# A change to a kernel

A Trainium2 kernel in raw Bass. Each change is traced through the code before it is run; then its result is given, and at the end why.

## The inputs

From the reference program:

~~~python
kernel_name = 'mk_vit_tower_d2_tok_img768_r4_566277'
~~~

The reference program's inputs, by name, type and shape:

~~~text
x: float32 [32, 3, 96, 96]
L0_tok_W: float32 [192, 768]
L0_tok_b: float32 [192]
L0_attn_W_q: float32 [192, 192]
L0_attn_W_k: float32 [192, 192]
L0_attn_W_v: float32 [192, 192]
L0_ffn_input_ids: int32 [1, 512]
L0_ffn_gate_w: float32 [192, 8]
L0_ffn_gate_bias: float32 [8]
L0_ffn_w1: float32 [8, 192, 768]
L0_ffn_w2: float32 [8, 768, 192]
L0_ffn_w3: float32 [8, 192, 768]
L0_ffn_w1s: float32 [192, 768]
L0_ffn_w2s: float32 [768, 192]
L0_ffn_w3s: float32 [192, 768]
L1_attn_Wq: float32 [192, 192]
L1_attn_Wk: float32 [192, 192]
L1_attn_Wv: float32 [192, 192]
L1_attn_Wu: float32 [192, 192]
L1_attn_Wg: float32 [36, 192]
L1_attn_Wo: float32 [192, 192]
L1_attn_prior_mu: float32 [1, 1, 12, 16]
L1_attn_prior_log_tau: float32 [1, 1, 12, 1]
L1_ffn_shared_gate: float32 [192, 384]
L1_ffn_shared_up: float32 [192, 384]
L1_ffn_shared_down: float32 [384, 192]
L1_ffn_routed_gate: float32 [3, 192, 384]
L1_ffn_routed_up: float32 [3, 192, 384]
L1_ffn_routed_down: float32 [3, 384, 192]
L1_ffn_router_w: float32 [192, 3]
L1_ffn_routing_bias: float32 [3]
~~~

## The kernel

This version passes the check below. Parts that the changes do not touch are left out, as marked.

~~~python
from contextlib import ExitStack
import concourse.bass as bass
from concourse import mybir
F32 = mybir.dt.float32
F32R = mybir.dt.float32r
I32 = mybir.dt.int32
ALU = mybir.AluOpType
ACT = mybir.ActivationFunctionType
AX = mybir.AxisListType
IMAGES, CHANNELS, SIDE, PATCH = 32, 3, 96, 16
SEQ = (SIDE // PATCH) ** 2
TOK = IMAGES * SEQ
D = 192
P = 128
TILES = TOK // P
CH = 3
CHW = TOK // CH
PATCH_K = CHANNELS * PATCH * PATCH // P
GI = 3
GW = GI * SEQ
# ... lines 21 to 24 left out
HEADS = 12
HD = D // HEADS
# ... lines 27 to 32 left out
PICKS = 2
WT = 256
WORKS = (PICKS * TOK - E0) // WT + E0
SLOTS = WORKS * WT
FULL = -(-TOK // WT)
# ... lines 38 to 41 left out
LN_TILES = (((0, 4), (4, 7), (7, 9)),) + (((0, 3), (3, 6), (6, 9)),) * 3
LN_BANKS = (((5, 6), (7, 0), (1, 4)), ((4, 5), (4, 5), (7, 4)), ((0, 1), (6, 7), (0, 1)), ((4, 5), (4, 5), (7, 6)))
XW1 = D + 1
ZROWS = SLOTS // P // 4
SPARE = P * ZROWS
RING = (5, 6, 2)
# ... lines 48 to 53 stand in the diff
C_TRI = C_MASK + GW
C_COS = C_TRI + GW
C_SIN = C_COS + HD
C_T = C_SIN + HD
C_RT = C_T + 1
C_NRT = C_RT + 1
C_LOW = C_NRT + 1
# ... lines 61 to 64 left out
NCONST = C_WORK + WORKS
R_TOKB = 0
R_GB = R_TOKB + D
R_RB = R_GB + E0
R_MU = R_RB + E1P
R_TAU = R_MU + D
NROWS = R_TAU + HEADS
# ... lines 72 to 81 left out
OUTPUT = [(k, n, OUT_BANKS[i], next((OUT_ORDER[j] for j in range(i - 1, -1, -1) if OUT_BANKS[j] == OUT_BANKS[i]),
# ... lines 83 to 87 left out
        self.width = width
        self.fc = width // P
        self.cols = 4 * width + self.fc * D
        self.pieces = 4 + 2
MOE0, MOE1 = Moe(E0, F0), Moe(E1, F1)
class Steps:
    def __init__(self, eng, sem):
        self.eng, self.sem, self.n = eng, sem, 0
    def step(self, ins):
        ins.then_inc(self.sem, 1)
        self.n += 1
    def settle(self):
        self.eng.wait_ge(self.sem, self.n)
    def link(self, ins):
        self.step(ins)
        self.settle()
def tower(nc, patches, tokw, consts, rows, wa, l1w, wo, moe0w, moe0d, moe1w, xs, ys, out):
    xs = nc.dram_tensor("marked_rows", (SLOTS, XW1), F32, kind="Internal").ap()
    ys = ys.rearrange("w s d -> (w s) d")
    with ExitStack() as ctx:
# ... lines 108 to 118 left out
        const = sb("const", [P, NCONST])
        row = sb("row", [P, NROWS])
# ... lines 121 to 141 left out
        tau = sb("tau", [GW, HEADS])
        tmu = sb("tmu", [GW, D])
        tden = sb("tden", [GW, HEADS])
# ... lines 145 to 162 left out
        W0 = []
        with r1a:
            for b in range(2):
                W0.append(dict(
                    stage=sb(f"stage{b}", [P, 4 * F0], F32, r1a),
# ... lines 168 to 195 left out
        with r1b:
# ... lines 197 to 199 left out
            qkw = sb("qkw", [GW, 2, 2, 2, HEADS, SLOT], F32, r1b)
# ... lines 201 to 209 left out
            for b in range(2):
                W1.append(dict(
                    stage=sb(f"stage1{b}", [P, MOE1.cols], F32, r1b),
# ... lines 213 to 223 left out
        ld_stage = [sem(f"ld_stage{b}") for b in range(2)]
# ... lines 225 to 235 left out
        rt_z, rt_neg, rt_e, rt_u, rt_ln, rt_sp, rt_sc = (
            sem("rt_" + s) for s in ("z", "neg", "e", "u", "ln", "sp", "sc"))
# ... lines 238 to 240 left out
        ld_w2 = [sem(f"ld_w2{b}") for b in range(2)]
        ld_x = [sem(f"ld_x{b}") for b in range(4)]
        marked, copied, numbered = sem("marked"), sem("copied"), sem("numbered")
        st_y = [sem(f"st_y{b}") for b in range(2)]
# ... lines 245 to 250 left out
        (l1_proj, l1_out, l1_chain, l1_read, l1_s, l1_ex, l1_eg, l1_tau, l1_zero) = (
            sem("l1_" + s) for s in ("proj", "out", "chain", "read", "s", "ex", "eg", "tau", "zero"))
# ... lines 253 to 270 left out
        PBLK = [(2 * j, min(2 * j + 2, TILES)) for j in range(5)]
        @block.sync
        def _(sp):
            sp.dma_start(tokw_sb[:], tokw).then_inc(ld_tokw, 16)
            for j, (t0, t1) in enumerate(PBLK):
                a, b = t0 * P * PATCH_K, t1 * P * PATCH_K
                sp.dma_start(patch[:, a:b], patches[:, a:b]).then_inc(ld_patch[j], 16)
                if j == 0:
                    sp.dma_start(row[:], rows).then_inc(ld_row, 16)
                    sp.dma_start(const[:], consts).then_inc(ld_const, 16)
            sp.dma_start(W0[0]["stage"][:, 0:2 * NWA], wa).then_inc(ld_stage[0], 16)
            sp.dma_start(W0[1]["stage"][:, 0:2 * QKVG], l1w).then_inc(ld_stage[1], 16)
            sp.dma_start(wo_sb[:], wo).then_inc(ld_wo, 16)
            S = moe_sems[0]
            sp.wait_ge(split_lo, 2)
            sp.dma_start(W0[0]["stage"][:], moe0w[0]).then_inc(ld_stage[0], 16)
            sp.dma_start(W0[0]["down"].rearrange("p a b -> p (a b)"), moe0d[0]).then_inc(ld_w2[0], 16)
            sp.wait_ge(zero_set, 2)
            xz = xs.rearrange("(p j) d -> p (j d)", p=P)
            for j in range(4):
                sp.dma_start(xz[:, j * ZROWS * XW1:(j + 1) * ZROWS * XW1],
                             zero[:].rearrange("p r d -> p (r d)")).then_inc(zeroed, 16)
            sp.wait_ge(split_lo, 4)
            sp.wait_ge(r_eid, 1)
            experts = {}
# ... lines 296 to 307 stand in the diff
                if n > 4:
                    sp.wait_ge(x_T, n - 4)
                    sp.wait_ge(st_y[n % 2], 16 * (n - 4 + n % 2))
                rows = xs[(n - 1) * WT:n * WT, :].rearrange("(a p) d -> p a d", p=P)
                sp.dma_start(XR[n % 4][:, :, 0:D], rows[:, :, 0:D]).then_inc(ld_x[n % 4], 16)
                sp.dma_start(XR[n % 4][:, :, D:256 + 1], rows[:, :, P:XW1]).then_inc(ld_x[n % 4], 16)
            load_weights(1)
            load_down(1)
            load_weights(2)
            sp.wait_ge(scattered, 16 * PICKS * TILES)
            load_rows(1)
            load_rows(2)
# ... lines 320 to 328 stand in the diff
                for j in range(PICKS):
                    a = SPARE + j * TOK + c * CHW
                    sp.dma_start(G[:, 3 * c:3 * c + 3, j, :], ys[a:a + CHW, :].rearrange(
                        "(t p) d -> p t d", p=P)).then_inc(ld_g[c], 16)
            sp.wait_ge(ln_var, 3 * CH)
            for n in range(MOE1.works):
                if n >= 2:
                    sp.wait_ge(moe_sems[1]["w_lo"], MOE1.pieces * (n - 1))
                sp.dma_start(W1[n % 2]["stage"][:], moe1w[n]).then_inc(ld_stage1[n % 2], 16)
            last = (MOE1.works - 1) * TILES
            for c in range(CH):
                sp.wait_ge(moe_sems[1]["acc_done"], last + 3 * (c + 1))
                sp.dma_start(out.rearrange("(t p) d -> p t d", p=P)[:, 3 * c:3 * c + 3, :],
                             H[:, 3 * c:3 * c + 3, :]).then_inc(stored, 16)
            sp.wait_ge(stored, 16 * CH)
        def moe_pe(pe, m, W, A, S, n, odd, first, between={}):
            FC = m.fc
            def gate_up(c):
                if first:
                    pe.wait_ge(ln_lo, 20 + 2 * c)
                if c == 0:
                    pe.wait_ge(S["w_lo"], n * m.pieces + m.pieces)
                for fc in range(FC):
                    par = ((3 * odd + c) * FC + fc) % 2
                    if not (first and c == 0 and fc < 2):
                        pe.wait_ge(S["h_ready"], n * (3 * FC) + (c * FC + fc - 1))
# ... lines 355 to 360 left out
                    last.then_inc(S["gu_ready"], 1)
            def down(nn, o, c):
                q = (o * 3 + c) % 2
                pe.wait_ge(S["hl_ready"], nn * (3 * FC) + (c + 1) * FC)
                for t in range(3):
                    d = 9 * nn + 3 * c + t
                    if d >= 4:
                        pe.wait_ge(S["acc_done"], d - 3)
# ... lines 369 to 381 left out
                    last.then_inc(S["down_ready"], 1)
# ... lines 383 to 416 left out
        def moe_weights_act(act, m, W, S, L, n, odd, i, used, n_pairs):
            if i == 0:
                act.wait_ge(L[odd], n_pairs)
                if used is not None:
                    act.wait_ge(S["down_ready"], used)
            src, hi = split_hi_piece(m, W, odd, i)
            nc.scalar.activation(hi, src, ACT.Copy).then_inc(S["w_hi"], 1)
        def moe_weights_pool(pool, m, W, S, n, odd, pieces=None):
            for i in range(m.pieces) if pieces is None else pieces:
                if i or n:
                    pool.wait_ge(S["w_lo"], n * m.pieces + i)
                pool.wait_ge(S["w_hi"], n * m.pieces + (i + 1))
                src, hi, dst = split_lo_piece(m, W, odd, i)
                nc.gpsimd.tensor_tensor(dst, src, hi.bitcast(F32), ALU.subtract).then_inc(S["w_lo"], 1)
        def moe_act(act, m, W, A, S, L, n, odd, first, last, n_pairs, between={}):
            FC = m.fc
            for c in range(CH):
                for fc in range(FC):
                    par = ((3 * odd + c) * FC + fc) % 2
                    k1 = c * FC + fc + 1
                    act.wait_ge(S["gu_ready"], n * (3 * FC) + k1)
                    if not (first and k1 <= 2):
                        act.wait_ge(S["h_ready"], n * (3 * FC) + (k1 - 2))
                    nc.scalar.activation(A["s"][par][:], bank[par][:, 0:CHW], ACT.Silu).then_inc(S["silu_ready"], 1)
# ... lines 441 to 445 left out
                    if not last and 0 <= i < m.pieces:
                        used = n * 9 if not first else None
                        moe_weights_act(act, m, W, S, L, n + 1, 1 - odd, i, used, n_pairs)
        def moe_high(act, m, A, S, n, odd, k):
# ... lines 450 to 452 left out
            act.wait_ge(S["h_ready"], n * (3 * FC) + (k + 1))
# ... lines 454 to 461 left out
        def moe_acc(dve, m, S, n, c, weight):
            for t in range(3):
                tile = 3 * c + t
                dve.wait_ge(S["down_ready"], n * 9 + (tile + 1))
                if weight is None:
                    nc.vector.tensor_tensor(H[:, tile, :], bank[4 + (9 * n + tile) % 4][:, 0:D], H[:, tile, :],
                                            ALU.add).then_inc(S["acc_done"], 1)
                else:
                    dve.wait_ge(S["acc_done"], n * 9 + (tile - 8))
                    nc.vector.scalar_tensor_tensor(
                        out=H[:, tile, :], in0=bank[4 + (9 * n + tile) % 4][:, 0:D], scalar=weight(tile),
                        in1=H[:, tile, :], op0=ALU.mult, op1=ALU.add).then_inc(S["acc_done"], 1)
        def moe_dve(dve, m, A, S, n, odd, first, weight, before, between={}):
            FC = m.fc
            for c in range(CH):
                for fc in range(FC):
                    par = ((3 * odd + c) * FC + fc) % 2
                    k1 = c * FC + fc + 1
                    dve.wait_ge(S["gu_ready"], n * (3 * FC) + k1)
                    dve.wait_ge(S["silu_ready"], n * (3 * FC) + k1)
                    if not (first and k1 <= 2):
                        dve.wait_ge(S["hl_ready"], n * (3 * FC) + (k1 - 2))
                    nc.vector.tensor_tensor(A["hf"][par][:], bank[2 + par][:, 0:CHW], A["s"][par][:],
                                            ALU.mult).then_inc(S["h_ready"], 1)
                    if not (first and k1 == 1):
                        moe_low(dve, m, A, S, n, odd, k1 - 2)
                    if k1 in between:
                        between[k1]()
                if c == 0 and not first:
                    moe_acc(dve, m, S, n - 1, 2, before)
                elif c > 0:
# ... lines 493 to 498 stand in the diff
                xc = slice(c * CHW, (c + 1) * CHW)
                xpart = [X01h[:, xc], X01h[:, xc], X01l[:, xc], X2h[:, xc], X2l[:, xc]]
            else:
                h, l = XWh[n], XWl[n]
                xpart = [h[:, 0:WT], h[:, 0:WT], l[:, 0:WT], h[:, WT:2 * WT], l[:, WT:2 * WT]]
            return list(zip(xpart, ws))
        def gate_bank(fc, routed):
# ... lines 506 to 539 stand in the diff
                    if isinstance(n, int) and n == 1:
# ... lines 541 to 549 stand in the diff
        def e_rows(pe, n, at, loaded):
            pe.wait_ge(ld_x[at], loaded)
            if isinstance(n, int) and n == 1:
                pe.wait_ge(S0["acc_done"], 3)
            else:
                pe.wait_ge(x_lo, n - 1)
            for half in range(2):
                for t in range(WT // P):
# ... lines 558 to 568 stand in the diff
                                 ACT.Copy).then_inc(S0["w_hi"], 1)
        def e_split_low(engine, eng, n, par):
            for i in range(4):
                eng.wait_ge(S0["w_hi"], n * 4 + (i + 1))
                if i or not isinstance(n, int) or n:
                    eng.wait_ge(S0["w_lo"], n * 4 + i)
                mat, two = i // 2, i % 2
                src = W0[par]["stage"][:, (2 * mat + two) * F0:(2 * mat + two + 1) * F0]
                if two:
                    dst = W0[par]["t"][64:P, mat, :]
                    ins = engine.tensor_tensor(dst, src[64:P], dst.bitcast(F32), ALU.subtract)
                else:
# ... lines 581 to 592 stand in the diff
                    e_split_act(act, *following[:2], fc, *following[2:])
                if fc in between:
                    between[fc]()
            if rows is not None:
                e_rows_high(act, *rows)
        def e_rows_high(act, n, par, used):
            act.wait_ge(x_T, n)
# ... lines 600 to 623 stand in the diff
                e_rows_low(dve, *rows)
            if before is not None:
                before()
        def e_rows_low(dve, n, par):
# ... lines 628 to 636 stand in the diff
            if sent is not None:
                dve.wait_ge(st_y[par], sent)
            for t in range(WT // P):
                dve.wait_ge(S0["down_ready"], n * 2 + (8 + t))
                nc.vector.tensor_copy(YO[par][:, t, :], bank[e_bank(t)][:, 0:D]).then_inc(y_done, 1)
        @block.tensor
        def _(pe):
            def transposes(k, c):
# ... lines 645 to 647 left out
                t0, t1 = LN_TILES[k][c]
# ... lines 649 to 653 left out
            def embed(j, tiles):
                t0, t1 = PBLK[j]
# ... lines 656 to 766 left out
            e_gate_up(pe, 0, 0, 0, 0, range(1, 2))
# ... lines 768 to 774 left out
            router(3 * D, E0, range(6, 9), rt_z)
            e_gate_up(pe, 0, 0, 0, 0, range(2, FC0))
            pe.wait_ge(r_sel, 1)
            nc.tensor.matmul(bank[7][:, 0:(TILES + 1) * E0], const[:, C_ONE:C_ONE + P], selsum[:], start=True,
# ... lines 779 to 801 stand in the diff
            e_pe(4, 0, (1, 64), 32)
            with pe.Fori(0, (WORKS - 8) // 4, 1) as i:
                e_pe(i * 4 + 5, 1, (2, i * 32 + 64), i * 32 + 48)
                e_pe(i * 4 + 6, 0, (3, i * 32 + 64), i * 32 + 48)
                e_pe(i * 4 + 7, 1, (0, i * 32 + 64), i * 32 + 64)
                e_pe(i * 4 + 8, 0, (1, i * 32 + 96), i * 32 + 64)
# ... lines 808 to 814 stand in the diff
            def chain(i):
                kind, j = CHAIN[i]
# ... lines 817 to 822 stand in the diff
                    for g in range(g0, g1):
                        last = nc.tensor.matmul(bank[b][0:GW, (g - g0) * D:(g - g0 + 1) * D], tri,
                                                QK[:, g, 2 * D:3 * D], start=True, stop=True)
                    last.then_inc(l1_chain, 1)
# ... lines 827 to 847 left out
            for g in range(GROUPS):
# ... lines 849 to 853 left out
                pe.wait_ge(ln_lo, 12 + 2 * -(-min((g + 1) * GW, TOK) // CHW) if g != 6 else 18)
# ... lines 855 to 899 left out
            def head_out(i):
                kind, n, b, used = OUTPUT[i]
                if i == 0:
                    pe.wait_ge(l1_read, len(CHAIN))
                if used is not None:
                    pe.wait_ge({"t": l1_oTc, "f": l1_h}[used[0]], used[1] + 1)
# ... lines 906 to 951 left out
            for n in range(MOE1.works):
                down = moe_pe(pe, MOE1, W1, A1, S1, n, n % 2, n == 0,
# ... lines 954 to 956 left out
        def _(act):
# ... lines 958 to 961 left out
            def high(k, c):
                act.wait_ge(ln_xt, 3 * k + c + 1)
                t0, t1 = LN_TILES[k][c]
                for x, b in zip((X01h, X2h), LN_BANKS[k][c]):
                    nc.scalar.activation(x[:, t0 * P:t1 * P], bank[b][:, 0:(t1 - t0) * P], ACT.Copy).then_inc(ln_hi, 1)
            def split_weights(s, wh, w2, n):
                act.wait_ge(ld_stage[s], 16)
                nc.scalar.activation(wh[:], W0[s]["stage"][:, 0:n], ACT.Copy).then_inc(split_hi, 1)
                nc.scalar.activation(w2[:], W0[s]["stage"][:, n:2 * n], ACT.Copy).then_inc(split_hi, 1)
# ... lines 971 to 983 left out
            def exponents(b):
                g0, g1 = BATCHES[b]
                act.wait_ge(a0_shift, b + 1)
                nc.scalar.activation(Pm[:, g0:g1, :], Pm[:, g0:g1, :], ACT.Exp,
                                     scale=float(D) ** -0.5).then_inc(a0_exp, 1)
# ... lines 989 to 1013 left out
            for i in range(4):
                projected_qk(1, i)
            turned_out(0)
# ... lines 1017 to 1022 stand in the diff
                e_split_act(act, 0, 0, i, 32, None)
            for i in range(2):
                projected_v(1, i)
            exponents(2)
# ... lines 1027 to 1030 left out
            e_split_act(act, 0, 0, 3, 32, None)
# ... lines 1032 to 1038 left out
            def softplus():
                high(1, 2)
                for c in range(CH):
                    t0, t1 = LN_TILES[1][c]
                    act.wait_ge(ln_y, 3 + c + 1)
                    nc.scalar.activation(Y2[:, t0:t1, 0:D], Y[:, t0:t1, 0:D], ACT.Copy).then_inc(copied, 1)
                act.wait_ge(rt_neg, 1)
                nc.scalar.activation(rt[1][:], rt[1][:], ACT.Exp).then_inc(rt_e, 1)
                act.wait_ge(rt_u, 1)
                nc.scalar.activation(rt[3][:], rt[2][:], ACT.Ln).then_inc(rt_ln, 1)
# ... lines 1049 to 1072 stand in the diff
                    nc.scalar.activation(QK[:, g, half * L1H:(half + 1) * L1H],
                                         bank[(2 * g + half) % 6][0:GW, 0:L1H], ACT.Copy).then_inc(l1_out, 1)
            def exps(b):
                g0, g1 = BATCHES[b]
                act.wait_ge(l1_out, 2 * g1)
                nc.scalar.activation(EG[:, g0:g1, :], QK[:, g0:g1, 4 * D:QKVG], ACT.Exp, scale=-1.0).then_inc(l1_eg, 1)
                act.wait_ge(l1_read, CHAIN.index(("st", b)) + 1)
                cols = slice(g0 * GW, g1 * GW)
                nc.scalar.activation(sT[:, cols], sT[:, cols], ACT.Exp).then_inc(l1_ex, 1)
# ... lines 1082 to 1193 left out
        def _(pool):
# ... lines 1195 to 1201 left out
            for s, (st, wh, wl, w2, n) in enumerate(((0, WAh, WAl, WA2, NWA), (1, L1h, L1l, L12, QKVG))):
                stage = W0[st]["stage"]
                pool.wait_ge(split_hi, 2 * s + 1)
                pool.wait_ge(*((split_lo, 2 * s) if s else (pads, 4)))
                nc.gpsimd.tensor_tensor(wl[:], stage[:, 0:n], wh[:].bitcast(F32), ALU.subtract).then_inc(split_lo, 1)
# ... lines 1207 to 1214 left out
            pool.wait_ge(S0["w_lo"], 4)
# ... lines 1216 to 1221 left out
            for t in range(TILES):
                for j, rows in enumerate((Y, Y2)):
                    nc.gpsimd.indirect_dma_start(
                        out=xs, out_offset=bass.IndirectOffsetOnAxis(ap=idx[:, j, t:t + 1], axis=0),
                        in_=rows[:, t, 0:XW1], in_offset=None).then_inc(scattered, 16)
            pool.wait_ge(scattered, 16 * PICKS * TILES)
            e_split_low(nc.gpsimd, pool, 2, 0)
            def send_home(n):
                pool.wait_ge(x_T, n)
                for t in range(WT // P):
                    pool.wait_ge(y_done, n * 2 + (t - 1))
                    nc.gpsimd.indirect_dma_start(
                        out=ys, out_offset=bass.IndirectOffsetOnAxis(ap=XR[n % 4][:, t, 256:257].bitcast(I32), axis=0),
                        in_=YO[n % 2][:, t, :], in_offset=None).then_inc(st_y[n % 2], 16)
            for n in range(3, WORKS + 1):
                if n > 4:
                    pool.wait_ge(st_y[n % 2], 16 * (n - 4 + n % 2))
                e_split_low(nc.gpsimd, pool, n, n % 2)
# ... lines 1240 to 1249 stand in the diff
                g0, g1 = PAIRS[j]
                n, hh = g1 - g0, HD // 2
                pool.wait_ge(l1_out, 2 * g1)
                src = QK[:, g0:g1, 0:2 * D].rearrange("p g (h d) -> p g h d", d=HD)
                B4 = rotB[j % 2][:, 0:n, :].rearrange("p g (h d) -> p g h d", d=HD)
                for i in range(2):
                    a, b = i * hh, (1 - i) * hh
                    table = const[0:GW, C_SIN + a:C_SIN + a + hh].unsqueeze(1).unsqueeze(1)
                    nc.gpsimd.tensor_tensor(B4[:, :, :, a:a + hh], src[:, :, :, b:b + hh],
                                            table.to_broadcast([GW, n, 2 * HEADS, hh]), ALU.mult).then_inc(l1_rb, 1)
# ... lines 1260 to 1276 left out
            def head_norm(b, ready, factor, op, done):
                g0, g1 = BATCHES[b]
                pool.wait_ge(ready, b + 1)
# ... lines 1280 to 1292 left out
            for g in range(GROUPS):
# ... lines 1294 to 1307 left out
                pool.wait_ge(S1["w_lo"], i + 1)
# ... lines 1309 to 1313 left out
        def _(dve):
            own = Steps(dve, dve_step)
            def statistics(k, c):
                t0, t1 = LN_TILES[k][c]
# ... lines 1318 to 1323 left out
                nc.vector.tensor_scalar(ve[:, t0:t1], mv[:, t0:t1, 1], EPS, None, ALU.add).then_inc(ln_var, 1)
            def normal(k, c):
                t0, t1 = LN_TILES[k][c]
# ... lines 1327 to 1332 left out
                nc.vector.tensor_copy(Y[:, t0:t1, D:256], Y[:, t0:t1, P:D]).then_inc(ln_y, 1)
            def low(k, c):
                t0, t1 = LN_TILES[k][c]
                for i, (xl, xh) in enumerate(((X01l, X01h), (X2l, X2h))):
                    dve.wait_ge(ln_hi, 6 * k + 2 * c + i + 1)
                    nc.vector.tensor_tensor(xl[:, t0 * P:t1 * P], bank[LN_BANKS[k][c][i]][:, 0:(t1 - t0) * P],
                                            xh[:, t0 * P:t1 * P].bitcast(F32), ALU.subtract).then_inc(ln_lo, 1)
# ... lines 1340 to 1352 left out
            def share(sc, E, comb_out, clip):
# ... lines 1354 to 1359 left out
                own.link(nc.vector.reciprocal(rsum[1][:], rsum[0][:]))
                own.link(nc.vector.tensor_tensor(comb_out, rnk.rearrange("p (t e) -> p t e", e=E),
                                                 rsum[1][:].unsqueeze(2).to_broadcast([P, TILES, E]), ALU.mult))
            def pair(b, t0, t1):
                return bank[b][:, 0:(t1 - t0) * D].rearrange("p (t d) -> p t d", d=D)
            dve.wait_ge(ld_const, 16)
            counts = const[:, C_WORK:C_WORK + WORKS]
            own.link(nc.vector.tensor_reduce(lane[:, 0:1], const[:, C_BEFORE:C_BEFORE + P], AX.X, ALU.add))
            own.link(nc.vector.tensor_scalar(lane[:, 1:2], lane[:, 0:1], -1.0, float(P - 1), ALU.mult, ALU.add))
            nc.vector.tensor_scalar(token[:], counts[:, 0:TILES], float(P), lane[:, 1:2], ALU.mult,
                                    ALU.add).then_inc(numbered, 1)
            own.link(nc.vector.tensor_scalar(lane[:, 0:1], lane[:, 1:2], float(ZROWS), None, ALU.mult))
# ... lines 1372 to 1377 stand in the diff
                own.step(nc.vector.tensor_tensor(H[:, t0:t1, :], pair(j, t0, t1), bias.to_broadcast([P, t1 - t0, D]),
                                                 ALU.add))
            def shift(b):
                g0, g1 = BATCHES[b]
# ... lines 1382 to 1384 left out
                own.link(nc.vector.tensor_tensor(
                    pm, bank[S_BANK[b]][0:GW, 0:n * GW].rearrange("p (g q) -> p g q", q=GW),
                    amask.unsqueeze(1).to_broadcast([GW, n, GW]), ALU.add))
# ... lines 1388 to 1390 left out
            def divide(b):
# ... lines 1392 to 1397 left out
                nc.vector.tensor_tensor(pm, pm, rr[:, g0:g1].unsqueeze(2).to_broadcast([GW, n, GW]),
                                        ALU.mult).then_inc(a0_p, 1)
            def attended(b):
                for i in range(2 * b, 2 * b + 2):
                    t0, t1, at = BACK[i]
# ... lines 1403 to 1464 left out
            def choose():
# ... lines 1466 to 1468 left out
                for t in range(TILES):
                    ins = nc.vector.tensor_tensor(selsum[:, (t + 1) * E0:(t + 2) * E0], selsum[:, t * E0:(t + 1) * E0],
# ... lines 1471 to 1501 left out
            def experts():
# ... lines 1503 to 1508 left out
                nc.vector.tensor_scalar(eid[:], eidf[:], 1.0, float(E0), ALU.add, ALU.min).then_inc(r_eid, 1)
# ... lines 1510 to 1516 left out
            for fc in range(2):
                e_clip(dve, 0, fc, CHW)
                e_product(dve, 0, 0, fc, CHW)
# ... lines 1520 to 1523 left out
            e_product(dve, 0, 0, 2, CHW)
            e_clip(dve, 0, 4, CHW)
            bases()
            slots()
            e_product(dve, 0, 0, 3, CHW)
            e_clip(dve, 0, 5, CHW)
# ... lines 1530 to 1565 stand in the diff
                    for t in range(3 * c, 3 * c + 3):
                        own.step(nc.vector.scalar_tensor_tensor(
                            out=H[:, t, :], in0=G[:, t, j, :], scalar=wpick[:, j, t:t + 1], in1=H[:, t, :],
                            op0=ALU.mult, op1=ALU.add))
                    own.settle()
# ... lines 1571 to 1576 stand in the diff
            normal(2, 1)
            mixture(2)
            low(2, 1)
            statistics(2, 2)
            normal(2, 2)
            low(2, 2)
            def gw(ap):
                return ap.rearrange("p g (h d) -> p g h d", d=HD)
            def chain(i):
# ... lines 1586 to 1590 left out
                if kind == "us":
# ... lines 1592 to 1598 left out
                    nc.vector.tensor_tensor(ES[:, g0:g1, HEADS:2 * HEADS], UB[:, g0:g1],
                                            tden[:].unsqueeze(1).to_broadcast([GW, n, HEADS]),
                                            ALU.mult).then_inc(l1_s, 1)
                elif kind == "st":
# ... lines 1603 to 1605 left out
                    nc.vector.tensor_tensor(
                        sT[:, g0 * GW:g1 * GW].rearrange("p (i s) -> p i s", s=SEQ), src,
                        m.unsqueeze(2).to_broadcast([HEADS, n * GI, SEQ]), ALU.subtract).then_inc(l1_read, 1)
# ... lines 1609 to 1611 left out
                else:
# ... lines 1613 to 1624 left out
                    nc.vector.tensor_tensor(ga, cum[:, :, HEADS:2 * HEADS], be, ALU.mult).then_inc(l1_read, 1)
# ... lines 1626 to 1628 left out
            def cosines(j):
# ... lines 1630 to 1633 left out
                nc.vector.tensor_tensor(gw(rotA[j % 2][:, 0:n, :]), gw(QK[:, g0:g1, 0:2 * D]),
                                        table.to_broadcast([GW, n, 2 * HEADS, HD]), ALU.mult).then_inc(l1_ra, 1)
# ... lines 1636 to 1640 left out
            def widen_queries(j):
# ... lines 1642 to 1652 left out
                nc.vector.tensor_tensor(CK[o][:, 1, 0:n, :], ES[:, g0:g1, HEADS:2 * HEADS],
                                        rn[o][:, 0:n, HEADS:2 * HEADS], ALU.mult).then_inc(l1_ck, 1)
# ... lines 1655 to 1662 left out
                for i in range(3):
                    ins = nc.vector.tensor_tensor(
# ... lines 1665 to 1670 left out
            def masks(g):
                if g >= 2:
                    dve.wait_ge(l1_O, g - 1)
                for k in range(3):
                    dve.wait_ge(l1_A, 3 * g + k + 1)
                    nc.vector.tensor_tensor(
                        AT[g % 2][:, 4 * k:4 * k + 4, :], bank[3 + k][0:GW, 0:4 * GW].rearrange(
                            "p (h q) -> p h q", q=GW),
                        tri.unsqueeze(1).to_broadcast([GW, 4, GW]), ALU.mult).then_inc(l1_Am, 1)
            def head_means(b):
# ... lines 1681 to 1683 left out
                nc.vector.tensor_scalar(HM[:, g0:g1], HM[:, g0:g1], 1.0 / HD, None, ALU.mult).then_inc(l1_mu, 1)
# ... lines 1685 to 1690 left out
            def head_factors(b):
                g0, g1 = BATCHES[b]
                dve.wait_ge(l1_std, b + 1)
                nc.vector.reciprocal(HR[:, g0:g1], HV[:, g0:g1]).then_inc(l1_hr, 1)
# ... lines 1695 to 1748 left out
            def router1():
# ... lines 1750 to 1752 left out
                nc.vector.tensor_tensor(
                    z3.rearrange("p (t e) -> p t e", e=E1),
                    bank[7][:, 0:TILES * E1P].rearrange("p (t e) -> p t e", e=E1P)[:, :, 0:E1],
                    row[:, R_RB:R_RB + E1].unsqueeze(1).to_broadcast([P, TILES, E1]), ALU.add).then_inc(rt1_b, 1)
# ... lines 1757 to 1772 left out
def kernel(**inputs):
# ... lines 1774 to 1779 left out
    side = SIDE // PATCH
# ... lines 1781 to 1805 left out
    rows = np.broadcast_to(vec[None, :], (P, NROWS))
# ... lines 1807 to 1825 left out
    xs = nc.dram_tensor("slots_in", (SLOTS, D), F32, kind="Internal").ap()
# ... lines 1827 to 1830 left out
~~~

## The check

Each version is built for the chip and then run in the instruction-level simulator with its race detector on. The run must end, and the outputs must be finite and agree with the reference within bounds. A version can fail by a data race, a semaphore race, a deadlock, NaN or inf, wrong values, a read of memory that it has not written, or a refusal by the build. The simulator fills memory that was never written with NaN and refuses most reads of bytes that still belong to an earlier tile.

## Change 1, to the kernel above

~~~diff
--- before.py
+++ after.py
@@ -48,6 +48,10 @@
 S_BANK, PT_BANK, PV_BANK = (3, 7, 0), (1, 1, 0), ((3, 4), (7, 1), (2, 6))
 SHARED_AT = ((4, 0), (4, 1), (5, 0), (5, 1), (6, 0), (6, 1), (4, 0), (4, 1), (5, 0))
 SHARED_ADD = ((0, 2, 4), (2, 4, 5), (4, 6, 6), (6, 8, 4), (8, 9, 5))
+TAIL = WORKS + 1
+TAIL_AT = ((6, 0), (6, 1), (7, 0))
+TAIL_ADD = ((6, 8, 6), (8, 9, 7))
+AHEAD = 2
 BACK = ((0, 2, 3), (2, 3, 4), (3, 5, 7), (5, 6, 1), (6, 8, 6), (8, 9, 3))
 C_ID = 0
 C_MASK = C_ID + P
@@ -296,12 +300,18 @@
             def load_weights(n):
                 if n >= 2:
                     sp.wait_ge(S["w_lo"], 4 * (n - 1))
+                if n == TAIL:
+                    sp.dma_start(W0[n % 2]["stage"][:], moe0w[0]).then_inc(ld_stage[n % 2], 16)
+                    return
                 experts[n] = sp.value_load(eid[0:1, n - 1:n], min_val=1, max_val=E0)
                 sp.dma_start(W0[n % 2]["stage"][:], moe0w[bass.ds(experts[n], 1)].rearrange(
                     "e p c -> (e p) c")).then_inc(ld_stage[n % 2], 16)
             def load_down(n):
                 if n >= 2:
                     sp.wait_ge(S["down_ready"], 9 + 2 * (n - 2))
+                if n == TAIL:
+                    sp.dma_start(W0[n % 2]["down"].rearrange("p a b -> p (a b)"), moe0d[0]).then_inc(ld_w2[n % 2], 16)
+                    return
                 sp.dma_start(W0[n % 2]["down"].rearrange("p a b -> p (a b)"), moe0d[bass.ds(
                     experts[n], 1)].rearrange("e p c -> (e p) c")).then_inc(ld_w2[n % 2], 16)
             def load_rows(n):
@@ -320,9 +330,9 @@
             for n in range(2, WORKS + 1):
                 if n > 2:
                     load_rows(n)
-                if n < WORKS:
-                    load_weights(n + 1)
+                load_weights(n + 1)
                 load_down(n)
+            load_down(TAIL)
             for par in range(2):
                 sp.wait_ge(st_y[par], 16 * WORKS)
             for c in range(CH):
@@ -493,6 +503,10 @@
                     moe_acc(dve, m, S, n, c - 1, weight)
         FC0 = MOE0.fc
         S0, S1 = moe_sems
+        def units(n):
+            return (n + 1) * FC0 + AHEAD
+        TAIL_U = units(TAIL) - AHEAD
+        TAIL_D = 9 + 2 * WORKS
         def e_operands(n, c, w, cols):
             ws = [w["h"][cols], w["l"][cols], w["h"][cols], w["t"][cols], w["t"][cols]]
             if c is not None:
@@ -506,34 +520,34 @@
             return (0, 1, 7)[fc % 3] if routed else fc % 2
         def e_silu(fc, width, routed):
             return bank[gate_bank(fc, True)][:, 0:width] if routed else A0["s"][fc % 2][:, 0:width]
-        def e_gate_up(pe, q, n, par, c, units=range(MOE0.fc)):
+        def e_gate_up(pe, u, n, par, c, these=range(MOE0.fc)):
             width = WT if c is None else CHW
-            if units[0] == 0:
+            if these[0] == 0 or n == TAIL:
                 if c is None:
                     pe.wait_ge(x_lo, n)
                 pe.wait_ge(S0["w_lo"], n * 4 + 4)
-            for fc in units:
+            for fc in these:
                 if c is not None or (isinstance(n, int) and n == 1 and fc < 2):
-                    if not (isinstance(q, int) and q == 0 and fc < 2):
-                        pe.wait_ge(S0["silu_ready"], q * FC0 + (fc - 1))
+                    if not (isinstance(u, int) and u == 0 and fc < 2):
+                        pe.wait_ge(S0["silu_ready"], u + (fc - 1))
                 elif not (isinstance(n, int) and n == 1 and fc == 2):
-                    pe.wait_ge(S0["h_ready"], q * FC0 + (fc - 2))
-                if not (isinstance(q, int) and q == 0 and fc < 2):
-                    pe.wait_ge(S0["clip_ready"], q * FC0 + (fc - 1))
+                    pe.wait_ge(S0["h_ready"], u + (fc - 2))
+                if not (isinstance(u, int) and u == 0 and fc < 2):
+                    pe.wait_ge(S0["clip_ready"], u + (fc - 1))
                 for mat in range(2):
                     for i, (x, w) in enumerate(e_operands(par, c, W0[par], (slice(0, P), mat,
                                                                             slice(fc * P, fc * P + P)))):
                         b = 2 + fc % 2 if mat else gate_bank(fc, c is None)
                         last = nc.tensor.matmul(bank[b][:, 0:width], w, x, start=(i == 0), stop=(i == 4))
                 last.then_inc(S0["gu_ready"], 1)
-        def e_down(pe, q, qpar, n, par, shared, loaded):
-            pe.wait_ge(S0["h_ready"], q * FC0 + FC0)
+        def e_down(pe, u, qpar, n, par, shared, loaded, these=range(MOE0.fc)):
+            pe.wait_ge(S0["h_ready"], u + these[-1] + 1)
             pe.wait_ge(ld_w2[par], loaded)
             for t in range(3 if shared else 2):
                 if shared:
-                    at, side = SHARED_AT[3 * q + t]
+                    at, side = TAIL_AT[t] if n == TAIL else SHARED_AT[u // FC0 * 3 + t]
                     dst = bank[at][:, side * D:(side + 1) * D]
-                    if q == 2 and side == 0:
+                    if u == 2 * FC0 and side == 0:
                         pe.wait_ge(S0["acc_done"], at - 3)
                 else:
                     dst = bank[e_bank(t)][:, 0:D]
@@ -541,9 +555,9 @@
                         pe.wait_ge(S0["acc_done"], len(SHARED_ADD))
                     else:
                         pe.wait_ge(y_done, n * 2 + (t - 3))
-                for fc in range(FC0):
+                for fc in these:
                     last = nc.tensor.matmul(dst, A0["h"][qpar][:, fc, t * P:(t + 1) * P], W0[par]["down"][:, fc, :],
-                                            start=(fc == 0), stop=(fc == FC0 - 1))
+                                            start=(fc == these[0]), stop=(fc == these[-1]))
                 last.then_inc(S0["down_ready"], 1)
         def e_bank(t):
             return 4 + (1 + t) % 2
@@ -558,11 +572,11 @@
                     last = nc.tensor.transpose(bank[6][:, half * WT + t * P:half * WT + (t + 1) * P],
                                                XR[at][:, t, half * P:(half + 1) * P], ident)
             last.then_inc(x_T, 1)
-        def e_split_act(act, n, par, i, staged, q):
+        def e_split_act(act, n, par, i, staged, used):
             if i == 0:
                 act.wait_ge(ld_stage[par], staged)
-                if q is not None:
-                    act.wait_ge(S0["gu_ready"], q * FC0)
+                if used is not None:
+                    act.wait_ge(S0["gu_ready"], used)
             mat, two = i // 2, i % 2
             nc.scalar.activation(W0[par]["t" if two else "h"][:, mat, :],
                                  W0[par]["stage"][:, (2 * mat + two) * F0:(2 * mat + two + 1) * F0],
@@ -581,12 +595,12 @@
                     ins = engine.tensor_tensor(W0[par]["l"][:, mat, :], src, W0[par]["h"][:, mat, :].bitcast(F32),
                                                ALU.subtract)
                 ins.then_inc(S0["w_lo"], 1)
-        def e_act(act, q, width, following, rows, between={}):
+        def e_act(act, u, width, following, rows, between={}, these=range(MOE0.fc)):
             routed = width == WT
-            for fc in range(FC0):
-                act.wait_ge(S0["gu_ready"], q * FC0 + (fc + 1))
-                if not routed and not (isinstance(q, int) and q == 0 and fc < 2):
-                    act.wait_ge(S0["h_ready"], q * FC0 + (fc - 1))
+            for fc in these:
+                act.wait_ge(S0["gu_ready"], u + (fc + 1))
+                if not routed and not (isinstance(u, int) and u == 0 and fc < 2):
+                    act.wait_ge(S0["h_ready"], u + (fc - 1))
                 nc.scalar.activation(e_silu(fc, width, routed), bank[gate_bank(fc, routed)][:, 0:width],
                                      ACT.Silu).then_inc(S0["silu_ready"], 1)
                 if following is not None and fc < 4:
@@ -600,24 +614,24 @@
             if used is not None:
                 act.wait_ge(S0["gu_ready"], used)
             nc.scalar.activation(XWh[par][:], bank[6][:], ACT.Copy).then_inc(x_hi, 1)
-        def e_clip(dve, q, fc, width):
-            dve.wait_ge(S0["gu_ready"], q * FC0 + (fc + 1))
-            if width == CHW and not (q == 0 and fc < 2):
-                dve.wait_ge(S0["h_ready"], q * FC0 + (fc - 1))
+        def e_clip(dve, u, fc, width):
+            dve.wait_ge(S0["gu_ready"], u + (fc + 1))
+            if width == CHW and not (u == 0 and fc < 2):
+                dve.wait_ge(S0["h_ready"], u + (fc - 1))
             nc.vector.tensor_scalar(A0["t"][fc % 2][:, 0:width], bank[2 + fc % 2][:, 0:width], LIMIT, -LIMIT,
                                     ALU.min, ALU.max).then_inc(S0["clip_ready"], 1)
-        def e_product(dve, q, qpar, fc, width):
-            dve.wait_ge(S0["silu_ready"], q * FC0 + (fc + 1))
-            dve.wait_ge(S0["clip_ready"], q * FC0 + (fc + 1))
+        def e_product(dve, u, qpar, fc, width):
+            dve.wait_ge(S0["silu_ready"], u + (fc + 1))
+            dve.wait_ge(S0["clip_ready"], u + (fc + 1))
             nc.vector.scalar_tensor_tensor(out=A0["h"][qpar][:, fc, 0:width], in0=e_silu(fc, width, width == WT),
                                            scalar=SILU_LIMIT, in1=A0["t"][fc % 2][:, 0:width], op0=ALU.min,
                                            op1=ALU.mult).then_inc(S0["h_ready"], 1)
-        def e_dve(dve, q, qpar, width, freed, rows, before, between={}):
+        def e_dve(dve, u, qpar, width, freed, rows, before, between={}, these=range(MOE0.fc)):
             if freed is not None:
                 dve.wait_ge(S0["down_ready"], freed)
-            for fc in range(FC0):
-                e_clip(dve, q, fc, width)
-                e_product(dve, q, qpar, fc, width)
+            for fc in these:
+                e_clip(dve, u, fc, width)
+                e_product(dve, u, qpar, fc, width)
                 if fc in between:
                     between[fc]()
             if rows is not None:
@@ -628,9 +642,8 @@
             dve.wait_ge(x_hi, n)
             nc.vector.tensor_tensor(XWl[par][:], bank[6][:], XWh[par][:].bitcast(F32),
                                     ALU.subtract).then_inc(x_lo, 1)
-        def e_acc(dve, i):
-            t0, t1, at = SHARED_ADD[i]
-            dve.wait_ge(S0["down_ready"], t1)
+        def e_acc(dve, t0, t1, at, ready):
+            dve.wait_ge(S0["down_ready"], ready)
             nc.vector.tensor_tensor(H[:, t0:t1, :], bank[at][:, 0:(t1 - t0) * D].rearrange("p (t d) -> p t d", d=D),
                                     H[:, t0:t1, :], ALU.add).then_inc(S0["acc_done"], 1)
         def e_copy(dve, n, par, sent):
@@ -779,23 +792,23 @@
                              stop=False)
             nc.tensor.matmul(bank[7][:, 0:TILES * E0], const[:, C_BEFORE:C_BEFORE + P], sel[:], start=False,
                              stop=True).then_inc(r_pos, 1)
-            e_gate_up(pe, 1, 0, 0, 1)
+            e_gate_up(pe, FC0, 0, 0, 1)
             e_down(pe, 0, 0, 0, 0, True, 16)
-            e_down(pe, 1, 1, 0, 0, True, 16)
-            e_gate_up(pe, 2, 0, 0, 2)
+            e_down(pe, FC0, 1, 0, 0, True, 16)
+            e_gate_up(pe, 2 * FC0, 0, 0, 2, range(AHEAD))
             e_rows(pe, 1, 1, 32)
-            e_down(pe, 2, 0, 0, 0, True, 16)
+            e_down(pe, 2 * FC0, 0, 0, 0, True, 16, range(AHEAD))
             def e_pe(n, par, rows, w2_loaded):
                 if isinstance(n, int) and n == 1:
-                    e_gate_up(pe, n + 2, n, par, None, range(3))
+                    e_gate_up(pe, units(n), n, par, None, range(3))
                     e_rows(pe, n + 1, *rows)
-                    e_gate_up(pe, n + 2, n, par, None, range(3, FC0))
+                    e_gate_up(pe, units(n), n, par, None, range(3, FC0))
                 else:
-                    e_gate_up(pe, n + 2, n, par, None)
+                    e_gate_up(pe, units(n), n, par, None)
                     if rows is not None:
                         e_rows(pe, n + 1, *rows)
                 if w2_loaded is not None:
-                    e_down(pe, n + 1, 1 - par, n - 1, 1 - par, False, w2_loaded)
+                    e_down(pe, units(n - 1), 1 - par, n - 1, 1 - par, False, w2_loaded)
             e_pe(1, 1, (2, 32), None)
             e_pe(2, 0, (3, 32), 16)
             e_pe(3, 1, (0, 32), 32)
@@ -808,7 +821,9 @@
             for n in range(WORKS - 3, WORKS):
                 e_pe(n, n % 2, ((n + 1) % 4, 32 * ((n + 4) // 4)), 8 * n + 8 * (n % 2))
             e_pe(WORKS, 0, None, 8 * WORKS)
-            e_down(pe, WORKS + 2, 0, WORKS, 0, False, 8 * WORKS + 16)
+            e_down(pe, units(WORKS), 0, WORKS, 0, False, 8 * WORKS + 16)
+            e_gate_up(pe, TAIL_U, TAIL, 1, 2, range(AHEAD, FC0))
+            e_down(pe, TAIL_U, 1, TAIL, 1, True, 8 * WORKS + 16, range(AHEAD, FC0))
             transposes(2, 0)
             pe.wait_ge(split_lo, 4)
             l13 = (L1h, L1l, L12)
@@ -817,6 +832,8 @@
                 b = CHAIN_BANK[i]
                 if i >= 2:
                     pe.wait_ge(l1_read, i - 1 if i < CHAIN_AT[-1] else i)
+                else:
+                    pe.wait_ge(S0["acc_done"], len(SHARED_ADD) + len(TAIL_ADD))
                 if kind == "us":
                     g0, g1 = PAIRS[j]
                     pe.wait_ge(l1_out, 2 * g1)
@@ -1017,6 +1034,8 @@
             e_split_act(act, 0, 0, 0, 32, None)
             mixed_out(0)
             exponents(1)
+            act.wait_ge(l1_tau, 1)
+            nc.scalar.activation(tau[:], tau[:], ACT.Exp).then_inc(l1_tau, 1)
             for i in range(4):
                 projected_qk(2, i)
             for i in range(1, 3):
@@ -1049,24 +1068,26 @@
                 act.wait_ge(rt_sp, 1)
                 nc.scalar.activation(rt[4][:], rt[3][:], ACT.Sqrt).then_inc(rt_sc, 1)
             e_act(act, 0, CHW, None, None, {1: softplus})
-            e_act(act, 1, CHW, None, None)
+            e_act(act, FC0, CHW, None, None)
             for i in range(4):
                 e_split_act(act, 1, 1, i, 32, None)
-            e_act(act, 2, CHW, None, None)
+            e_act(act, 2 * FC0, CHW, None, None, these=range(AHEAD))
             for i in range(4):
-                e_split_act(act, 2, 0, i, 48, 3)
+                e_split_act(act, 2, 0, i, 48, 2 * FC0 + AHEAD)
             e_rows_high(act, 1, 1, None)
-            e_act(act, 3, WT, None, None, {3: lambda: e_rows_high(act, 2, 0, None)})
-            e_act(act, 4, WT, (3, 1, 48, 4), (3, 1, 24))
-            e_act(act, 5, WT, (4, 0, 64, 5), (4, 0, 30))
-            e_act(act, 6, WT, (5, 1, 64, 6), (5, 1, 36))
+            e_act(act, units(1), WT, None, None, {3: lambda: e_rows_high(act, 2, 0, None)})
+            e_act(act, units(2), WT, (3, 1, 48, units(2)), (3, 1, units(2)))
+            e_act(act, units(3), WT, (4, 0, 64, units(3)), (4, 0, units(3)))
+            e_act(act, units(4), WT, (5, 1, 64, units(4)), (5, 1, units(4)))
             with act.Fori(0, (WORKS - 6) // 2, 1) as i:
-                e_act(act, i * 2 + 7, WT, (i * 2 + 6, 0, i * 16 + 80, i * 2 + 7), (i * 2 + 6, 0, i * 12 + 42))
-                e_act(act, i * 2 + 8, WT, (i * 2 + 7, 1, i * 16 + 80, i * 2 + 8), (i * 2 + 7, 1, i * 12 + 48))
-            e_act(act, WORKS + 1, WT, (WORKS, 0, 8 * WORKS + 32, WORKS + 1), (WORKS, 0, FC0 * (WORKS + 1)))
-            e_act(act, WORKS + 2, WT, None, None)
-            act.wait_ge(l1_tau, 1)
-            nc.scalar.activation(tau[:], tau[:], ACT.Exp).then_inc(l1_tau, 1)
+                e_act(act, i * 12 + units(5), WT, (i * 2 + 6, 0, i * 16 + 80, i * 12 + units(5)),
+                      (i * 2 + 6, 0, i * 12 + units(5)))
+                e_act(act, i * 12 + units(6), WT, (i * 2 + 7, 1, i * 16 + 80, i * 12 + units(6)),
+                      (i * 2 + 7, 1, i * 12 + units(6)))
+            e_act(act, units(WORKS - 1), WT, (WORKS, 0, 8 * WORKS + 32, units(WORKS - 1)),
+                  (WORKS, 0, units(WORKS - 1)))
+            e_act(act, units(WORKS), WT, (TAIL, 1, 8 * WORKS + 32, units(WORKS)), None)
+            e_act(act, TAIL_U, CHW, None, None, these=range(AHEAD, FC0))
             def project(g):
                 act.wait_ge(l1_proj, g + 1)
                 for half in range(2):
@@ -1240,10 +1261,16 @@
                 pool.wait_ge(S0["w_lo"], 4 * n + 4)
                 if n > 3:
                     send_home(n - 3)
-            for n in range(WORKS - 2, WORKS + 1):
-                send_home(n)
+            pool.wait_ge(S0["w_lo"], 4 * WORKS + 4)
+            send_home(WORKS - 2)
+            pool.wait_ge(st_y[0], 16 * (WORKS - 2))
+            e_split_low(nc.gpsimd, pool, TAIL, 1)
+            pool.wait_ge(S0["w_lo"], 4 * TAIL + 4)
+            send_home(WORKS - 1)
+            send_home(WORKS)
             for par in range(2):
                 pool.wait_ge(st_y[par], 16 * WORKS)
+            pool.wait_ge(S0["down_ready"], TAIL_D + 3)
             nc.gpsimd.memset(qkw[:].rearrange("p a b c h d -> p (a b c h) d")[:, :, 3 * HD:SLOT], 0.0).then_inc(l1_zero, 1)
             pool.wait_ge(l1_zero, 1)
             def rotate(j):
@@ -1372,6 +1399,16 @@
             nc.vector.tensor_scalar(spare[:], counts[:, 0:ZROWS], lane[:, 0:1], None, ALU.add).then_inc(numbered, 1)
             dve.wait_ge(ld_row, 16)
             bias = row[:, R_TOKB:R_TOKB + D].unsqueeze(1)
+            nc.vector.tensor_scalar(tau[:], row[0:GW, R_TAU:R_TAU + HEADS], -50.0, 30.0, ALU.max,
+                                    ALU.min).then_inc(l1_tau, 1)
+            def prior():
+                dve.wait_ge(l1_tau, 2)
+                own.step(nc.vector.tensor_tensor(tmu[:].rearrange("p (h d) -> p h d", d=HD),
+                                                 row[0:GW, R_MU:R_MU + D].rearrange("p (h d) -> p h d", d=HD),
+                                                 tau[:].unsqueeze(2).to_broadcast([GW, HEADS, HD]), ALU.mult))
+                own.link(nc.vector.tensor_scalar(tden[:], tau[:], const[0:GW, C_T:C_T + 1], None, ALU.add))
+                own.link(nc.vector.reciprocal(tau[:], tden[:]))
+                own.link(nc.vector.tensor_scalar(tden[:], tau[:], -1.0 / float(HD) ** 0.5, None, ALU.mult))
             def embedded(j):
                 t0, t1 = PBLK[j]
                 dve.wait_ge(tok_done, j + 1)
@@ -1530,36 +1567,29 @@
             e_product(dve, 0, 0, 4, CHW)
             experts()
             e_product(dve, 0, 0, 5, CHW)
-            e_dve(dve, 1, 1, CHW, None, None, None)
+            e_dve(dve, FC0, 1, CHW, None, None, None)
             e_split_low(nc.vector, dve, 1, 1)
-            for i in range(3):
-                e_acc(dve, i)
-            e_dve(dve, 2, 0, CHW, 3, None, None)
-            e_rows_low(dve, 1, 1)
-            for i in range(3, 5):
-                e_acc(dve, i)
-            e_dve(dve, 3, 1, WT, 6, None, None, {3: lambda: e_rows_low(dve, 2, 0)})
-            e_dve(dve, 4, 0, WT, 9, (3, 1), lambda: e_copy(dve, 1, 1, None))
-            e_dve(dve, 5, 1, WT, 11, (4, 0), lambda: e_copy(dve, 2, 0, None))
-            e_dve(dve, 6, 0, WT, 13, (5, 1), lambda: e_copy(dve, 3, 1, 32))
-            with dve.Fori(0, (WORKS - 6) // 2, 1) as i:
-                e_dve(dve, i * 2 + 7, 1, WT, i * 4 + 15, (i * 2 + 6, 0), lambda: e_copy(dve, i * 2 + 4, 0, i * 32 + 32))
-                e_dve(dve, i * 2 + 8, 0, WT, i * 4 + 17, (i * 2 + 7, 1), lambda: e_copy(dve, i * 2 + 5, 1, i * 32 + 64))
-            e_dve(dve, WORKS + 1, 1, WT, 2 * WORKS + 3, (WORKS, 0), lambda: e_copy(dve, WORKS - 2, 0, 16 * WORKS - 64))
-            e_dve(dve, WORKS + 2, 0, WT, 2 * WORKS + 5, None, lambda: e_copy(dve, WORKS - 1, 1, 16 * WORKS - 32))
-            e_copy(dve, WORKS, 0, 16 * WORKS - 32)
-            t_col, inv_t, neg_inv_t = (const[0:GW, c:c + 1] for c in (C_T, C_RT, C_NRT))
-            nc.vector.tensor_scalar(tau[:], row[0:GW, R_TAU:R_TAU + HEADS], -50.0, 30.0, ALU.max,
-                                    ALU.min).then_inc(l1_tau, 1)
-            dve.wait_ge(l1_tau, 2)
-            own.step(nc.vector.tensor_tensor(tmu[:].rearrange("p (h d) -> p h d", d=HD),
-                                             row[0:GW, R_MU:R_MU + D].rearrange("p (h d) -> p h d", d=HD),
-                                             tau[:].unsqueeze(2).to_broadcast([GW, HEADS, HD]), ALU.mult))
-            own.link(nc.vector.tensor_scalar(tden[:], tau[:], t_col, None, ALU.add))
-            own.link(nc.vector.reciprocal(tau[:], tden[:]))
-            own.link(nc.vector.tensor_scalar(tden[:], tau[:], -1.0 / float(HD) ** 0.5, None, ALU.mult))
+            prior()
             share(sc, E0, comb[:], True)
             weights()
+            for t0, t1, at in SHARED_ADD[0:3]:
+                e_acc(dve, t0, t1, at, t1)
+            e_dve(dve, 2 * FC0, 0, CHW, 3, None, None, these=range(AHEAD))
+            e_rows_low(dve, 1, 1)
+            for t0, t1, at in SHARED_ADD[3:5]:
+                e_acc(dve, t0, t1, at, t1)
+            e_dve(dve, units(1), 1, WT, 6, None, None, {3: lambda: e_rows_low(dve, 2, 0)})
+            e_dve(dve, units(2), 0, WT, 9, (3, 1), lambda: e_copy(dve, 1, 1, None))
+            e_dve(dve, units(3), 1, WT, 11, (4, 0), lambda: e_copy(dve, 2, 0, None))
+            e_dve(dve, units(4), 0, WT, 13, (5, 1), lambda: e_copy(dve, 3, 1, 32))
+            with dve.Fori(0, (WORKS - 6) // 2, 1) as i:
+                e_dve(dve, i * 12 + units(5), 1, WT, i * 4 + 15, (i * 2 + 6, 0), lambda: e_copy(dve, i * 2 + 4, 0, i * 32 + 32))
+                e_dve(dve, i * 12 + units(6), 0, WT, i * 4 + 17, (i * 2 + 7, 1), lambda: e_copy(dve, i * 2 + 5, 1, i * 32 + 64))
+            e_dve(dve, units(WORKS - 1), 1, WT, 2 * WORKS + 3, (WORKS, 0), lambda: e_copy(dve, WORKS - 2, 0, 16 * WORKS - 64))
+            e_dve(dve, units(WORKS), 0, WT, 2 * WORKS + 5, None, lambda: e_copy(dve, WORKS - 1, 1, 16 * WORKS - 32))
+            e_copy(dve, WORKS, 0, 16 * WORKS - 32)
+            e_dve(dve, TAIL_U, 1, CHW, 2 * WORKS + 7, None, None, these=range(AHEAD, FC0))
+            t_col, inv_t, neg_inv_t = (const[0:GW, c:c + 1] for c in (C_T, C_RT, C_NRT))
             def mixture(c):
                 dve.wait_ge(ld_g[c], 16 * PICKS)
                 for j in range(PICKS):
@@ -1571,6 +1601,9 @@
             mixture(0)
             statistics(2, 0)
             normal(2, 0)
+            for t0, t1, at in TAIL_ADD:
+                e_acc(dve, t0, t1, at, TAIL_D + t1 - 6)
+            dve.wait_ge(S0["acc_done"], len(SHARED_ADD) + len(TAIL_ADD))
             mixture(1)
             low(2, 0)
             statistics(2, 1)
~~~

### Trace

1. The hunks in order:
 - Constants: `TAIL = WORKS + 1`, `TAIL_AT` (banks 6, 6, 7), `TAIL_ADD`, `AHEAD = 2`.
 - sync: `load_weights` and `load_down` gain a TAIL branch (expert 0 into `W0[1]`); the loop also calls `load_weights` for TAIL, and `load_down(TAIL)` follows the loop.
 - Helpers: work index `q` becomes unit base `u`; `these` selects units; `units(n) = (n+1)*FC0 + AHEAD`.
 - `e_acc` takes explicit arguments.
 - PE: chunk 2 does units 0 and 1 early and the rest after work WORKS; `chain` gains an `acc_done` wait.
 - ACT: `tau` Exp moved early; TAIL split added after the last work's.
 - Pool: TAIL low split among the last `send_home` calls; `down_ready` wait before the `qkw` memset.
 - DVE: `prior`, `share`, `weights` moved early; tail units and `TAIL_ADD` added.

2. Unit arithmetic. The old `i * 12 + 42` against one work per `FC0` gives FC0 = 6. Chunks 0 and 1 make 12 units and chunk 2 adds 2, so 14 = `units(1)`. Work n ends at `units(n)+6 = units(n+1)`. After WORKS (W) the count is 6W+14. `TAIL_U` = 6W+12 and the first tail unit is fc=2, so fc=2 waits for `gu_ready >= 6W+15`, exactly its own increment. It agrees.

3. Does the gate bank rotation survive the short chunk? Work 1 has u=14: fc=0 waits `silu_ready >= 13`, the read of bank 0 by chunk 2 fc=0; fc=1 waits 14, bank 1. `clip_ready` 13 and 14 cover banks 2 and 3, as AHEAD is even. Work 1 fc=3 waits `h_ready >= 15`, its own fc=0 in bank 0. Work 2 fc=0 waits h >= u-2 = 18, work 1 fc=3 in bank 0. The middle trips repeat this.

4. Tail fc=2 writes bank 0, where work W's fc=3 holds an in-place silu that `e_product` reads. Besides `w_lo`, its own waits are only `silu_ready` and `clip_ready` at 6W+13. Is the product read done? The preceding `e_down(pe, units(WORKS), ...)` waits `h_ready >= 6W+14` on the same queue. That closes banks 0, 1 and 7.

5. Tail scratch. ACT fc=4 waits `h_ready >= 6W+15`, the product of tail fc=2, before reusing `s[0]`; `e_clip` uses the same figure for `t`. Tail products go to `h[1]` with freed `2 * WORKS + 7` = 9+2(W-1), the downs of work W-1, the last reader. Chunk 2's two units in `h[0]` are freed at 3 and read by downs 7 to 9; work 2 waits 9.

6. Weight staging. The alternating buffers require even WORKS; the existing parity of the final calls agrees. `ld_stage[1]` gets l1w (16), W/2 works (16+8W), then TAIL: 8W+32, the value in the split. The TAIL load waits `w_lo >= 4W`, when W-1 has left that stage. `ld_w2[1]` reaches 8W, then 8W+16, as `e_down` asks. `load_down(TAIL)` waits `down_ready >= 2W+7`, the last use of `W0[1]["down"]`. The split overwrites `h`/`t` after `gu_ready >= units(W)`, the end of W-1's gate work. Work 2's split of `W0[0]` waits 14, after both early units.

7. Register-valued indices: `these[0] == 0 or n == TAIL` short-circuits in the `Fori` calls, because `these` starts at 0. The `n == TAIL` in `e_down` is evaluated only for shared calls with Python integers. `u // FC0 * 3 + t` with u=12 gives 6, 7, 8, correct for `SHARED_AT`.

8. Deadlock through Pool? Pool sends W-2, waits `st_y[0] >= 16*(W-2)` (works 2..W-2 of even parity, 32 each: 16(W-2)), then the TAIL split needs ACT during work W. Work W's DVE side needs `st_y[1]` at 16W-32, meaning works to W-3, already sent; `e_copy(WORKS)` needs `st_y[0]` 16W-32, sent before the split. PE's down of W needs `y_done` for W-1, which needs no later send. Sync reaches the TAIL load after `load_rows(W)`, and `load_down(W)` afterwards waits only on earlier downs. No cycle.

9. Banks 6 and 7. Tail downs write bank 6: its last readers are the XW copies of work W, closed by `x_lo >= W` before work W's gate matmuls. Bank 7 is closed in step 4. Halves (6,0) and (6,1) are sequential complete groups; the Trainium skill's PSUM page says the first matmul clears bits, not data. `e_acc` reads bank 6 at TAIL_D+2 and bank 7 at TAIL_D+3, both halves done. Bank 5 and 4 copies of work W are not touched. Later `transposes(2, 1)` writes 6 and 7; `normal(2, 1)` is on DVE behind the `acc_done` wait of 7, though the wait inside `transposes` is left out. `chain` i<2 has its own wait.

10. Same-engine reads of H: the tail add reads tiles 6 to 8 written by shared adds 4 and 5. PE waited `acc_done >= 5` before work 1's downs, and DVE waited on later downs, so the order is carried. `mixture(1)` and `(2)` follow the wait for 7; `mixture(0)` touches tiles 0 to 2 only, disjoint from the tail tiles. Values: units 0,1 plus 2..5 sum to the full expert 0 for chunk 2.

11. Early `tau`: DVE writes it after `ld_row`; ACT waits `l1_tau` 1 and makes it 2; `prior` waits 2. `C_T` comes from const behind `ld_const`. `tmu`'s read of `tau` is settled by the following link before reciprocal overwrites it. `tau`, `tmu` and `tden` are plain `sb` tensors, not in r1a or r1b. `share` needs `rt_sc`, produced by `softplus` in ACT's first pass. `weights` is left out.

12. Overlaid memory. r1b seems to share space with r1a. Pool's `qkw` memset waits TAIL_D+3. ACT's QK writes follow PE projections issued after the tail; the TensorE page states matmuls complete in order. `moe1w` loads wait `ln_var` 9, produced after the tail adds. `G` is loaded after `st_y` alone; its allocation is left out, so its overlap with `W0` or `A0` cannot be decided here. Tail operands X01/X2 at columns 768 to 1151 are not rewritten by `high(2, 0)`, which covers 0 to 383.

13. No fault follows from the printed lines. The riskiest new access is the tail's write into the gate banks holding work W's in-place silu, closed by `pe.wait_ge(S0["h_ready"], u + these[-1] + 1)` in the preceding down. The residual doubt is hidden overlays of `G` and the scratch of `weights`. The forecast is a pass.

Verdict before the run: it passes the check (chance of passing: 82 in 100).

### Result

The version passed the check. It also gave the right result on a Trainium2 chip.

## Why change 1 passed

A near version failed with a data race:

~~~text
RaceCondition: Single-core race (core 0)
WRITE(qkw) without proper synchronization with prior op READ(w0h1) which is PE instruction #1726, but this WRITE is only synchronized with PE instructions through #1723.
Prior Instruction I-2379 :  PE Matmult out=[dt.float32@bank0_set:[[512, 128], [1, 384]]] in=[dt.float32r@X_set+1956:[[4752, 128], [1, 384]], dt.float32r@w0h1_set+256:[[1536, 128], [1, 128]]] start_tensor_calc=False stop_tensor_calc=False tile_size=(128, 128) tile_position=(0, 0) 
Current Instruction I-5354 :  PL Memset wait:S[st_y1]>=256 out=[dt.float32@qkw_set+48:[[6144, 108], [64, 96], [1, 16]]] mode=Const constant=0  update:S[l1_zero]++1
~~~

From that version to this one:

~~~diff
--- before.py
+++ after.py
@@ -1271,4 +1271,5 @@
             for par in range(2):
                 pool.wait_ge(st_y[par], 16 * WORKS)
+            pool.wait_ge(S0["down_ready"], TAIL_D + 3)
             nc.gpsimd.memset(qkw[:].rearrange("p a b c h d -> p (a b c h) d")[:, :, 3 * HD:SLOT], 0.0).then_inc(l1_zero, 1)
             pool.wait_ge(l1_zero, 1)
~~~

The place most easily broken is memory reuse. The tail unit makes PE read `W0[1]["h"]` after `e_down(pe, units(WORKS), ...)`, while Pool's memset writes `qkw`, which the message shows overlying `w0h1`. The code's new `pool.wait_ge(S0["down_ready"], TAIL_D + 3)` keeps it right. `16 * WORKS` is 256 in the message, so WORKS is 16, `TAIL_D` is 41 and the wait asks for 44, reached by the tail's third down. The tail gate matmuls precede that down on PE, and the TensorE page of the Trainium skill says matmuls complete in program order.

The near version lacked only that line. Its two `st_y` waits reach back through `y_done` to work WORKS's downs, and before the change no W0 read by PE came later. The message reports sync through PE #1723 and a read at #1726. That matmul has width 384, bank 0, `w0h1` offset 256 (`mat` 0, `fc` 2), and both start and stop False. It is very likely the third matmul of the tail's first unit, whose weight is again `w["h"]`. The rule, from the message, is that a write over aliased memory needs proper synchronization with the prior reads of those bytes, here a wait that covers the last PE reader.

The trace in hindsight. The forecast was right. Step 12 decided it: "Pool's `qkw` memset waits TAIL_D+3". Recounted with WORKS = 16: `TAIL_U` 108, first tail `gu_ready` 111, `ld_stage[1]` 160, `st_y[0]` 224 before the tail split, final `acc_done` 7. Step 12 only supposed the overlay ("seems to share"); the message confirms it. It did not say that the `st_y` waits had stopped covering PE's reads, and step 13 ranked the gate banks first, a place closed by `h_ready` 110. Steps 9, 11 and 12 lean on left-out lines for the wait in `transposes`, `weights`, and the place of `G`. The pass settles those doubts for the simulator; the chip gave the right result, though that does not prove every order.

To carry over. When work is moved after the point that later waits were built to cover, check each write into memory that overlays its operands: a completion semaphore of the earlier work no longer orders that write behind the moved reads.
